# A change to a kernel

A Trainium2 kernel in raw Bass. Each change is traced through the code before it is run; then its result is given, and at the end why.

## The inputs

The reference program's inputs, by name, type and shape:

~~~text
x: float32 [16, 100, 256]
ctx_768: float32 [16, 361, 192]
mask_BxS2_bf1: bool [16, 361]
L0_attn_Wqkv: float32 [768, 256]
L0_attn_bqkv: float32 [768]
L0_attn_Wr: float32 [257, 16]
L0_attn_br: float32 [257]
L0_xattn_W_Q: float32 [256, 256]
L0_xattn_W_K: float32 [192, 256]
L0_xattn_W_V: float32 [192, 256]
L0_xattn_W_O: float32 [256, 256]
L0_xattn_ln_lat_g: float32 [256]
L0_xattn_ln_lat_b: float32 [256]
L0_xattn_ln_in_g: float32 [192]
L0_xattn_ln_in_b: float32 [192]
L0_ffn_U1: float32 [256, 64]
L0_ffn_V1: float32 [64, 1024]
L0_ffn_b1: float32 [1024]
L0_ffn_U2: float32 [1024, 64]
L0_ffn_V2: float32 [64, 256]
L0_ffn_b2: float32 [256]
L1_attn_qkv_w: float32 [768, 256]
L1_attn_qkv_b: float32 [768]
L1_attn_out_w: float32 [256, 256]
L1_attn_out_b: float32 [256]
L1_xattn_Wq: float32 [256, 256]
L1_xattn_Wk: float32 [192, 256]
L1_xattn_Wv: float32 [192, 256]
L1_xattn_Wo: float32 [256, 256]
L1_ffn_router_w: float32 [8, 256]
L1_ffn_router_b: float32 [8]
L1_ffn_w_up: float32 [8, 512, 256]
L1_ffn_w_down: float32 [8, 256, 512]
L1_ffn_shared_w_up: float32 [1, 512, 256]
L1_ffn_shared_w_down: float32 [1, 256, 512]
~~~

## The kernel

This version passes the check below. Parts that the changes do not touch are left out, as marked.

~~~python
from contextlib import ExitStack
import concourse.bass as bass
from concourse import mybir
from concourse.alu_op_type import AluOpType as ALU
ACT = mybir.ActivationFunctionType
AX = mybir.AxisListType.X
F32, BF16, U8 = mybir.dt.float32, mybir.dt.bfloat16, mybir.dt.uint8
F32R = mybir.dt.float32r
B, T, D = 16, 100, 256
S, DC = 361, 192
G = 4
GT = G * T
C = D // 128
CK = DC // 2
JT = [(0, 128), (128, 128), (256, S - 256)]
FF, RANK = 1024, 64
E, F = 8, 512
# ... lines 18 to 22 left out
BIG = 3.3895313892515355e38
EPS = 1e-5
PIECES = [0, 0, 1, 0, 2, 1]
WPIECES = [0, 1, 0, 2, 0, 1]
NSTACK = 16 * len(PIECES)
WSLOTS = 3
# ... lines 29 to 42 stand in the diff
        if name == phase:
            assert i < uses, (ring, phase, i)
            return before + i + 1
        before += uses
    raise KeyError(phase)
S0_STEPS = {(h, s): [(n, 0)] for h in range(4) for s, n in enumerate(("content", "rows"))}
# ... lines 49 to 77 left out
class Self:
    heads, scale, hgs, keys, tiles, lead = 16, 0.25, 4, T, [(0, T)], 2
    def __init__(self, phase, relative, steps, last, then):
        self.p, self.relative, self.steps, self.last, self.then = phase, relative, steps, last, then
class Cross:
    keys, tiles, relative, last = S, JT, False, {}
    def __init__(self, phase, pre, heads, scale, masked, lead, steps):
        self.p, self.pre, self.heads, self.scale, self.masked = phase, pre, heads, scale, masked
        self.hgs, self.lead, self.steps = heads // 4, lead, steps
CROSS1 = Cross("C1", "P1", 8, float(32 ** -0.5), False, 1, C1_STEPS)
CROSS4 = Cross("C4", "P4", 16, 0.25, True, 3, C4_STEPS)
SELF0, SELF3 = Self("S0", True, S0_STEPS, S0_LAST, CROSS1), Self("S3", False, S3_STEPS, S3_LAST, CROSS4)
def beside(L, b, hg, slot):
    found = []
    for name, i in L.steps.get((hg, slot), []):
        if name in ("turn", "keys", "split", "values", "keysb", "mask", "qbd"):
            found += [(name, i, L, b + 1)] if b + 1 < G else []
        elif name in ("stats", "cz", "q"):
            found += [(name, i, L, b + 2)] if b + 2 < G else []
        elif name in ("out", "norm"):
            found += [(name, i, L, b - 1)] if b > 0 else []
        else:
            ahead = 3 if name == "content" else L.lead
            bb, hh = divmod(b * L.hgs + hg + ahead, L.hgs)
            if bb < G:
                found += [(name, 4 * hh + i if name == "head" else hh, L, bb)]
# ... lines 104 to 109 stand in the diff
            return ctx.enter_context(nc.sbuf_tensor(name, shape, dt))
        def sb_both(name, shape):
            with nc.sbuf_tensor(name, shape, F32) as plain:
                pass
            return plain, sb(name + "_r", shape, F32R)
        def sem(name):
            return ctx.enter_context(nc.semaphore(name))
        wqkv = {0: sb("wqkv0", [128, C, 3 * D]), 3: sb("wqkv3", [128, C, 3 * D])}
        bqk = {0: sb("bqk0", [128, 4]), 3: sb("bqk3", [128, 4])}
        bv = {0: sb("bv0", [T, D]), 3: sb("bv3", [T, D])}
# ... lines 120 to 129 left out
        rw, rb = sb("rw", [128, C, E]), sb("rb", [T, E])
# ... lines 131 to 156 left out
        rec = sb("rec", [T, 16])
        o = sb("o", [T, D])
        onT = sb("onT", [128, C, T])
# ... lines 160 to 166 left out
        def region(start, parts, shape, dt):
            size, n = (2 if dt == BF16 else 4), 1
            for s in shape:
                n *= s
            assert start % 4 == 0 and start + n * size <= UNION
            v = (union_r if dt == F32R else union)[0:parts, start // 4:(start + n * size) // 4]
            if dt == BF16:
                v = v.bitcast(dt)
            if len(shape) > 1:
                names = "abcd"[:len(shape)]
                v = v.rearrange(f"p ({' '.join(names)}) -> p {' '.join(names)}",
                                **{k: s for k, s in zip(names, shape)})
            return v
# ... lines 180 to 192 left out
        rowbias = region(26736, T, [2, S], F32)
        colbias = region(29624, 128, [2, 4], F32)
        hid = region(29696, 128, [8, GT], F32)
        ptok = region(0, 128, [GT], F32)
        qtok = region(1600, 128, [GT], F32)
        comb = region(0, T, [12, G, E], F32)
        ctop = region(1536, 128, [GT], F32)
        yT = region(3200, 128, [C, GT], F32)
        wh_slots = [region(6400, 128, [2, 1024], F32R), region(14592, 128, [2, 1024], F32R),
                    qbd_r[:].rearrange("p s n -> p (s n)")[:, 0:2048].rearrange("p (a n) -> p a n", a=2)]
        x_parts = region(22784, 128, [2, C, GT], F32R)
        hid_hi = region(36096, 128, [4, GT], F32R)
        hid_lo = region(29696, 128, [4, GT], F32R)
        masked = sb("masked", [T, 2, S])
        pieces = pT[:, 0].rearrange("p a n -> p (a n)").bitcast(BF16).rearrange("p (s c t) -> p s c t", s=3, c=C)
        rest = pT[:, 1, 0:C, :]
        k0_pieces = pT[:, 2].rearrange("p a n -> p (a n)").bitcast(BF16).rearrange("p (s c t) -> p s c t", s=3, c=C)
        k0_dram = nc.dram_tensor("k0_pieces", (3, D, GT), BF16).ap()
        kp_dram = nc.dram_tensor("k_pieces", (2, 3, D, S), BF16).ap()
        qp_dram = nc.dram_tensor("q_pieces", (3, D, GT), BF16).ap()
        banks = {r: [ctx.enter_context(nc.psum_tensor(f"{r}_{i}", [128, 512], F32)) for i in range(n)]
                 for r, n in DEPTH.items()}
        def bank(ring, n):
            return banks[ring][(n - 1) % DEPTH[ring]]
# ... lines 217 to 221 left out
        def gsem(name):
            s = sem(name)
            group_sems.append(s)
            return s
        full = {r: gsem(f"{r}_full") for r in DEPTH}
        done = {r: gsem(f"{r}_done") for r in DEPTH}
# ... lines 228 to 259 left out
        dve_step, pool_step = gsem("dve_step"), gsem("pool_step")
# ... lines 261 to 289 left out
        def q_operands(L, b, c, dst):
            per = L.heads // C
            m = mask16 if per == 8 else mask32
            return (dst[:, b % 2, c * per * T:(c + 1) * per * T].rearrange("p (h t) -> p h t", h=per),
                    qT[:, c, b * T:(b + 1) * T].unsqueeze(1).broadcast_to([128, per, T]), m[:].unsqueeze(2).broadcast_to([128, per, T]))
        def half(k):
            return experts[:, k // 2 % WSLOTS, k % 2 * 1024:(k % 2 + 1) * 1024]
        def wait_half_used(engine, k):
            e = k // 2
            if k % 2:
                engine.wait_ge(down_used, e + 1)
            else:
                engine.wait_ge(full["pb"], nth("pb", "M5", e * FC + FC - 1))
# ... lines 303 to 312 stand in the diff
                sync.dma_start(z[:], a["x"][0:G].rearrange("b t d -> t b d")).then_inc(x_in, 16)
                sync.dma_start(ident[:], a["ident"]).then_inc(w_const, 16)
                sync.dma_start(wqkv[0][:], a["wqkv0"]).then_inc(w_self0, 16)
                sync.dma_start(bqk[0][:], a["bqk0"]).then_inc(w_self0, 16)
                sync.dma_start(bv[0][:], a["bv0"].partition_broadcast(T)).then_inc(w_self0, 16)
# ... lines 318 to 322 left out
            def _(act):
# ... lines 324 to 338 left out
                act.dma_start(colmask[0:S - 256, 2, :], a["maskT"][256:S, :]).then_inc(w_cross4, 16)
# ... lines 340 to 342 left out
                act.dma_start(rb[:], a["rb"].partition_broadcast(T)).then_inc(w_router, 16)
            @block.vector
            def _(dve):
                nc.vector.memset(negones[:], -1.0).then_inc(made, 1)
                nc.vector.memset(rec[:], 1.0).then_inc(y_out, 1)
# ... lines 348 to 371 left out
                nc.vector.tensor_scalar(r, hb, pick[:, 0:1], None, ALU.mult).then_inc(made, 1)
                dve.wait_ge(made, 12)
                nc.vector.scalar_tensor_tensor(out=r2, in0=mb, scalar=pick[:, 1:2], in1=r, op0=ALU.mult, op1=ALU.add).then_inc(made, 1)
                dve.wait_ge(made, 13)
                nc.vector.scalar_tensor_tensor(out=wstack[:], in0=lb, scalar=pick[:, 2:3], in1=r2, op0=ALU.mult, op1=ALU.add).then_inc(made, 1)
                dve.wait_ge(made, 14)
        with nc.Fori(0, B // G, 1) as g:
            with nc.Block() as block:
                @block.sync
                def _(sync):
                    def load_cT(b):
                        src = a["ctxT"][bass.ds(g * G + b, 1)].rearrange("a d s -> (a d) s")
                        sync.dma_start(cT[:, b % 2, :, :], src.rearrange("(k p) s -> p k s", p=CK)).then_inc(cT_in[b % 2], 16)
# ... lines 385 to 394 left out
                    for b in range(G):
                        if b < 2:
                            sync.wait_ge(full["pa"], nth("pa", "S0", 6))
                        else:
                            sync.wait_ge(full["pk1"], kv_fill(CROSS1, b - 2, "pk1", 0))
                            sync.wait_ge(full["pk0"], kv_fill(CROSS1, b - 2, "pk0", 0))
                        src = a["ctx"][bass.ds(g * G + b, 1)].rearrange("a s d -> (a s) d")
                        sync.dma_start(cx[:, b % 2, 0:2, :], src[0:256, :].rearrange("(j p) d -> p j d", p=128)).then_inc(cx_in[b % 2], 16)
                        sync.dma_start(cx[0:S - 256, b % 2, 2, :], src[256:S, :]).then_inc(cx_in[b % 2], 16)
                    sync.wait_ge(full["pk0"], nth("pk0", "X1", 0))
# ... lines 405 to 411 stand in the diff
                        sync.dma_start(kp_dram[b % 2, 0].rearrange("(c p) k -> p c k", p=128), kxTb[:, b % 2, :, 0:S]).then_inc(k_out, 16)
                        for i in range(2):
                            sync.dma_start(kp_dram[b % 2, 1 + i].rearrange("(c p) k -> p c k", p=128), k_low[:, i]).then_inc(k_out, 16)
                        sync.wait_ge(k_out, 48 * (b + 1))
                        if b > 1:
                            sync.wait_ge(full["pb"], pb_exp(CROSS4, b - 2, 3, 2))
                        for s, piece in enumerate(WPIECES):
                            sync.dma_start(k4stack[16 * s:16 * s + 16, b % 2, :, 0:S], kp_dram[b % 2, piece].rearrange("(h d) k -> d h k", d=16)).then_inc(k4_in[b % 2], 16)
                        if b == 0:
# ... lines 421 to 424 left out
                            for part, (t0, t1) in enumerate(((0, T), (T, GT))):
                                for s, piece in enumerate(PIECES):
                                    sync.dma_start(q4stack[16 * s:16 * s + 16, :, t0:t1], qp_dram[piece].rearrange("(h d) t -> d h t", d=16)[:, :, t0:t1]).then_inc(q4_in[part], 16)
                        if b < 2:
                            sync.wait_ge(full["pk1"], kv_fill(CROSS4, b, "pk1", 2))
                            load_cT(b + 2)
                    sync.wait_ge(full["pb"], pb_exp(CROSS4, G - 1, 3, 2))
# ... lines 432 to 436 left out
                    for b in range(G):
                        sync.wait_ge(ln_done, LN["M5"] + b + 1)
                        sync.dma_start(out[bass.ds(g * G + b, 1)].rearrange("a t d -> (a t) d"), x[:, b, :]).then_inc(y_out, 16)
                @block.tensor
                def _(pe):
                    mm = nc.tensor.matmul
                    def claim(ring, n):
                        if n > DEPTH[ring]:
                            pe.wait_ge(done[ring], n - DEPTH[ring])
                        return bank(ring, n)
# ... lines 447 to 483 left out
                    def turn(L, b):
# ... lines 485 to 492 left out
                    def wait_context(L, b):
                        if L is CROSS1:
                            pe.wait_ge(done["pk0"], kv_fill(L, b, "pk0", 0))
                            pe.wait_ge(done["pk1"], kv_fill(L, b, "pk1", 0))
# ... lines 497 to 508 left out
                    def values(L, b, i):
# ... lines 510 to 550 left out
                    def exp_scores(L, b, hg, j):
# ... lines 552 to 558 left out
                        elif L is CROSS4:
# ... lines 560 to 570 left out
                            last.then_inc(full["pb"], 1)
# ... lines 572 to 580 left out
                        mm(p, negones[:, 0:J], dshift[:, d % 4, :], start=False, stop=True).then_inc(full["pb"], 1)
                    def times_v(L, b, hg):
                        d = hg_of(L, b, hg)
                        slot, p = d % 3, bank("po", 1)
                        if hg == 0:
                            n = nth("po", L.p, b)
                            if n > 1:
                                pe.wait_ge(done["po"], n - 1)
# ... lines 589 to 595 stand in the diff
                            for u in range(4):
                                h = 4 * hg + u
                                if isinstance(L, Self):
                                    v = v16[:, b, h, :]
                                else:
                                    v = vx[0:J, b % 2, j, 32 * h:32 * h + 32]
                                last = mm(p[32 * u:32 * u + 32, hg * T:(hg + 1) * T], v, pT[0:J, slot, j, u * T:(u + 1) * T],
                                          start=(j == 0), stop=(j == last_tile), skip_group_check=True)
                        if L is CROSS1:
                            for j, (j0, J) in enumerate(L.tiles):
                                for u in range(4):
                                    last = mm(p[32 * u:32 * u + 32, (2 + hg) * T:(3 + hg) * T], ones32[0:J, :], pT[0:J, slot, j, u * T:(u + 1) * T],
# ... lines 608 to 635 stand in the diff
                                turn(M, bb)
                            elif name == "keys":
                                keys(M, bb, i)
                            elif name == "values":
                                values(M, bb, i)
                            elif name == "content":
                                content(bb, i)
                            elif name == "rows":
                                rows(M, bb, i)
                            elif name == "head":
# ... lines 646 to 677 left out
                    wait_xT("X0")
# ... lines 679 to 683 left out
                    wait_xT("X1")
# ... lines 685 to 689 left out
                    wait_xT("X2")
                    project_T("pk0", nth("pk0", "F2", 0), u1, 0)
                    pe.wait_ge(done["pk0"], nth("pk0", "F2", 0))
                    NF = FF // 128
                    n_po = nth("po", "F2", 0)
                    for i in range(NF + LAG):
                        if i < NF:
                            n = nth("pb", "F2", i)
                            mm(claim("pb", n)[:, 0:GT], v1[:, i * 128:(i + 1) * 128], ptok, start=True, stop=True).then_inc(full["pb"], 1)
                        if i >= LAG:
# ... lines 700 to 702 left out
                            pe.wait_ge(done["pb"], nth("pb", "F2", f))
                            last = mm(bank("po", 1)[:, 0:GT], u2[:, f, :], hid[:, f, :], start=(f == 0), stop=(f == NF - 1))
                    last.then_inc(full["po"], 1)
                    pe.wait_ge(done["po"], n_po)
                    for b in range(G):
                        p = claim("pa", nth("pa", "F2", b))
                        mm(p[0:T, 0:D], qtok[:, b * T:(b + 1) * T], v2[:], start=True, stop=True).then_inc(full["pa"], 1)
                    pe.wait_ge(w_self3, 96)
                    transpose_x("X3", x, ln_done, [LN["F2"] + b + 1 for b in range(G)], range(G))
                    wait_xT("X3")
                    self_project(3, SELF3)
                    attention(SELF3, 3, "X4", x, ln_done, [LN["S3"] + b + 1 for b in range(G)])
                    transpose_x("X4", x, ln_done, [LN["S3"] + b + 1 for b in range(G)], [3])
                    wait_xT("X4")
                    for i in range(C):
                        project_T(*q_fill(CROSS4, i), wq[4], 128 * i)
                    attention(CROSS4, 4, "X5", x, ln_done, [LN["C4"] + b + 1 for b in range(G)])
# ... lines 720 to 733 stand in the diff
                            e, f = divmod(i, FC)
                            if f == 0:
                                pe.wait_ge(half_lo, 2 * e + 1)
                            p = claim("pb", nth("pb", "M5", i))
                            steps = [(w.rearrange("p (c f) -> p c f", c=C)[:, c, f * 128:(f + 1) * 128], x_parts[:, x, c, :])
# ... lines 739 to 741 left out
                            last.then_inc(full["pb"], 1)
# ... lines 743 to 757 left out
                        if i == FC:
                            pe.wait_ge(comb_made, 1)
                            p = claim("pk0", nth("pk0", "M5", 0))
                            for b in range(G):
                                last = nc.tensor.transpose(p[0:E, b * T:(b + 1) * T], comb[:, 11, b, :], ident[0:T, 0:T])
                            last.then_inc(full["pk0"], 1)
                            pe.wait_ge(done["pk0"], nth("pk0", "M5", 0))
                        if i % FC == 0 and 0 < i < chunks:
                            e = i // FC - 1
                            if e > 0:
                                pe.wait_ge(gated, FC * e)
                            else:
# ... lines 770 to 778 stand in the diff
                @block.scalar
                def _(act):
                    fn = nc.scalar.activation
                    def copy_xT(ph):
                        n = nth("pk0", ph, 0)
                        act.wait_ge(full["pk0"], n)
                        fn(xT[:, 0, :], bank("pk0", n)[:, 0:GT], ACT.Copy).then_inc(done["pk0"], 1)
                    def project_q(L):
                        for c in range(C):
                            ring, n = q_fill(L, c)
                            act.wait_ge(full[ring], n)
                            if L is CROSS4:
                                fn(pieces[:, 0, c, :], bank(ring, n)[:, 0:GT], ACT.Copy).then_inc(q_high, 1)
                            fn(qT[:, c, :], bank(ring, n)[:, 0:GT], ACT.Copy).then_inc(done[ring], 1)
# ... lines 793 to 795 left out
                    def self_project(li, L):
                        for i in range(4):
                            n = nth("pk0", L.p, i)
                            act.wait_ge(full["pk0"], n)
                            dst = (qT if i < C else kT)[:, i % C, :]
                            fn(dst, bank("pk0", n)[:, 0:GT], ACT.Identity, bias=bqk[li][:, i:i + 1]).then_inc(done["pk0"], 1)
                    def steps_beside(L, b, hg, slot):
                        for name, i, M, bb in beside(L, b, hg, slot):
                            if name == "turn":
                                n = kv_fill(M, bb, "pk0", 0)
                                act.wait_ge(full["pk0"], n)
                                fn(cT[:, bb % 2, 0, :], bank("pk0", n)[0:CK, 0:S], ACT.Identity, bias=in_gb[:, 2:3], scale=in_gb[:, 0:1]).then_inc(done["pk0"], 1)
                            elif name == "keys" and M is CROSS4:
# ... lines 809 to 812 left out
                                fn(kxTb[:, bb % 2, i, 0:S], bank("pk0", n)[:, 0:S], ACT.Copy).then_inc(k_high, 1)
                            elif name == "values":
                                J = JT[i][1]
                                n = kv_fill(M, bb, "pk1", (1 if M is CROSS1 else 0) + i)
                                act.wait_ge(full["pk1"], n)
                                src = bank("pk1", n)[0:J, 0:D]
                                if M is CROSS1:
                                    fn(vx[0:J, bb % 2, i, 0:D], src, ACT.Copy).then_inc(done["pk1"], 1)
# ... lines 821 to 824 left out
                            elif name == "split":
                                act.wait_ge(done["pk0"], kv_fill(M, bb, "pk0", i))
                                fn(k_low[:, 0, i, :], k_rest[:, i, :], ACT.Copy).then_inc(k_mid, 1)
                            elif name == "keys":
                                n = kv_fill(M, bb, "pk0", (1 if M is CROSS1 else 0) + i)
                                act.wait_ge(full["pk0"], n)
                                fn(kxT[:, bb % 2, i, :], bank("pk0", n)[:, 0:S], ACT.Copy).then_inc(done["pk0"], 1)
                    def attention(L):
                        for u in range(G * L.hgs):
# ... lines 834 to 837 left out
                            for j, (j0, J) in enumerate(L.tiles):
                                n = pb_exp(L, b, hg, j)
                                act.wait_ge(full["pb"], n)
                                src, dst = bank("pb", n)[0:J, 0:4 * T], pT[0:J, d % 3, j, :]
                                scale = 1.0 if L.relative else L.scale
                                if L is CROSS4:
                                    if hg == 0 and j == 0:
                                        act.wait_ge(bias_made, 3 * b + 3)
                                    fn(dst, src, ACT.Exp, bias=colbias[0:J, b % 2, j:j + 1], scale=scale).then_inc(done["pb"], 1)
                                else:
                                    fn(dst, src, ACT.Exp, scale=scale).then_inc(done["pb"], 1)
# ... lines 849 to 853 left out
                    def heads_out(L, b):
                        act.wait_ge(pv_done, hg_of(L, b, L.hgs - 1) + 1)
                        fn(oT[:].rearrange("p h t -> p (h t)"), bank("po", 1)[:, 0:4 * T], ACT.Copy).then_inc(done["po"], 1)
# ... lines 857 to 864 left out
                    for k in range(1, 13, 2):
                        n = nth("pb", "S0", k // 2)
                        act.wait_ge(full["pb"], n)
                        fn(pos[:, :, 8 * k:8 * k + 8], bank("pb", n)[0:T, :].rearrange("p (i m) -> p m i", i=8), ACT.Copy).then_inc(done["pb"], 1)
# ... lines 869 to 872 left out
                    fn(xT[:, 0, :], bank("pk0", n)[:, 0:GT], ACT.Identity, bias=lat_gb[:, 2:3], scale=lat_gb[:, 0:1]).then_inc(done["pk0"], 1)
# ... lines 874 to 879 left out
                    fn(ptok, bank("pk0", n)[:, 0:GT], ACT.Copy).then_inc(done["pk0"], 1)
                    for i in range(FF // 128):
                        n = nth("pb", "F2", i)
                        act.wait_ge(full["pb"], n)
                        fn(hid[:, i, :], bank("pb", n)[:, 0:GT], ACT.Gelu_apprx_tanh, bias=b1c[:, i:i + 1]).then_inc(done["pb"], 1)
                    act.wait_ge(full["po"], 1)
                    fn(qtok, bank("po", 1)[:, 0:GT], ACT.Identity, bias=one64[:]).then_inc(done["po"], 1)
# ... lines 887 to 895 left out
                    act.wait_ge(done["pk1"], nth("pk1", "X5", 0))
                    act.wait_ge(done["pk0"], nth("pk0", "X5", 0))
# ... lines 898 to 903 left out
                    for i in range(NE * FC + 1):
                        if i < NE * FC:
                            if i == FC + 1:
                                n = nth("pk0", "M5", 0)
                                act.wait_ge(full["pk0"], n)
                                fn(ctop[0:E, :], bank("pk0", n)[0:E, 0:GT], ACT.Copy).then_inc(done["pk0"], 1)
                            n = nth("pb", "M5", i)
                            act.wait_ge(full["pb"], n)
                            fn(hid[:, i % 4, :], bank("pb", n)[:, 0:GT], ACT.Silu).then_inc(done["pb"], 1)
                        if i > 0:
                            if i - 1 < FC:
                                act.wait_ge(done["pb"], nth("pb", "M5", i - 1))
# ... lines 916 to 923 left out
                def _(pool):
# ... lines 925 to 929 left out
                    def q_bf16(L, b):
                        if b > 1:
                            pool.wait_ge(full["pa"], pa_max(L, b - 2, L.heads - 1))
                        else:
                            pool.wait_ge(qbdb_made, QBDB[L.p] + 2)
                        for c in range(C):
                            nc.gpsimd.tensor_tensor(*q_operands(L, b, c, qbdb), ALU.mult).then_inc(qbdb_made, 1)
                    def diagonal_shifts(L, b, hg):
                        d = hg_of(L, b, hg)
                        if d >= 4:
                            for_L, bb, hh = owner(d - 4)
                            pool.wait_ge(full["pb"], pb_exp(for_L, bb, hh, len(for_L.tiles) - 1))
                        pool.wait_ge(done["pa"], pa_max(L, b, 4 * hg + 3 if isinstance(L, Cross) else hg))
                        dst = dshift[:, d % 4, :].rearrange("p (h t) -> p h t", h=4)
                        i3 = ident[0:T, 0:T].unsqueeze(1).broadcast_to([T, 4, T])
                        m = shift[:, b % 2, 4 * hg:4 * hg + 4].unsqueeze(2).broadcast_to([T, 4, T])
                        nc.gpsimd.tensor_tensor(dst, i3, m, ALU.mult).then_inc(dshift_made, 1)
# ... lines 947 to 951 left out
                    def inverse_std(what, b):
# ... lines 953 to 955 left out
                        nc.gpsimd.tensor_scalar(vare[0:P, r % 4, 0:n], mv[0:P, r % 4, 0:n, 1], EPS, None, ALU.add).then_inc(pool_step, 1)
# ... lines 957 to 959 left out
                    def attention(L):
# ... lines 961 to 970 left out
                        for u in range(G * L.hgs):
# ... lines 972 to 988 left out
                            if L is CROSS1 and hg == 0 and b + 1 < G:
                                if b > 0:
                                    pool.wait_ge(full["pb"], pb_exp(L, b - 1, L.hgs - 1, len(L.tiles) - 1))
# ... lines 992 to 1002 left out
                    pool.wait_ge(pv_done, hg_of(CROSS1, G - 1, 1) + 1)
# ... lines 1004 to 1014 left out
                def _(dve):
# ... lines 1016 to 1021 left out
                    def copy_xT(ph):
                        n = nth("pk1", ph, 0)
                        dve.wait_ge(full["pk1"], n)
                        v.tensor_copy(xT[:, 1, :], bank("pk1", n)[:, 0:GT]).then_inc(done["pk1"], 1)
                    def moments(src, what, b):
                        r = ASK[(what, b)]
                        then(v.bn_stats(bn6[0:T, r % 4, :], src))
                        v.bn_aggr(mv[0:T, r % 4, 0, :], bn6[0:T, r % 4, :]).then_inc(var_made, 1)
                    def normalised(dst, src, what, b, signal):
                        r = ASK[(what, b)]
                        dve.wait_ge(rstd_made, r + 1)
                        v.tensor_scalar(dst, src, mv[0:T, r % 4, 0, 0:1], rstd[0:T, r % 4, 0:1], ALU.subtract, ALU.mult).then_inc(signal, 1)
                    def split(src, last_copy, dst, made):
                        dve.wait_ge(done["pk0"], last_copy)
                        then(v.tensor_copy(dst[:, 0], src[:]))
                        then(v.tensor_tensor(rest[:], src[:], dst[:, 0], ALU.subtract))
# ... lines 1038 to 1044 stand in the diff
                        else:
                            ins.then_inc(done[ring], 1)
                            dve.wait_ge(done[ring], ring_n)
                    def sums_and_norms(ph, first):
                        for b in range(G + 1):
                            if b < G:
                                n = nth("pa", ph, first + b)
                                if b > 1:
                                    dve.wait_ge(ln_done, LN[ph] + b - 1)
                                dve.wait_ge(full["pa"], n)
                                add_x(bank("pa", n)[0:T, 0:D], b, n, "pa")
                                moments(y[:, b % 2, :], ph, b)
                            if b > 0:
                                normalised(x[:, b - 1, :], y[:, (b - 1) % 2, :], ph, b - 1, ln_done)
                    def self_values(li, L):
                        for b in range(G):
                            n = nth("pk1", L.p, b)
                            dve.wait_ge(full["pk1"], n)
                            v.tensor_tensor(v16[:, b, :, 0:16], bank("pk1", n)[0:T, 0:D].rearrange("p (h d) -> p h d", h=16),
                                            bv[li][:].rearrange("p (h d) -> p h d", h=16), ALU.add).then_inc(done["pk1"], 1)
# ... lines 1065 to 1079 left out
                    def turned(L, b):
                        n = kv_fill(L, b, "pk1", 0)
                        dve.wait_ge(full["pk1"], n)
                        v.tensor_scalar(cT[:, b % 2, 1, :], bank("pk1", n)[0:CK, 0:S], in_gb[:, 1:2], in_gb[:, 3:4], ALU.mult, ALU.add).then_inc(done["pk1"], 1)
                    def keys_bf16(L, b):
                        dve.wait_ge(done["pk0"], kv_fill(L, b, "pk0", USES["pk0"][L.pre] - 1))
                        v.tensor_copy(kxTb[:, b % 2, :, 0:S], kxT[:, b % 2, :, :]).then_inc(kTb_made, 1)
                    def mask_bias(b, batch):
                        row = rowmask[:, bass.ds(batch * S, S)]
                        v.tensor_scalar(rowbias[:, b % 2, :], row, 1.0, BIG, ALU.subtract, ALU.mult).then_inc(bias_made, 1)
                        for P, j0, j1 in ((128, 0, 2), (S - 256, 2, 3)):
                            col = colmask[0:P, j0:j1, bass.ds(batch, 1)].rearrange("p j a -> p (j a)")
                            v.tensor_scalar(colbias[0:P, b % 2, j0:j1], col, 1.0, BIG * CROSS4.scale, ALU.subtract, ALU.mult).then_inc(bias_made, 1)
                    def q_bf16(L, b, chunks=range(C)):
                        for c in chunks:
# ... lines 1095 to 1097 left out
                            v.tensor_tensor(*q_operands(L, b, c, qbdb), ALU.mult).then_inc(qbdb_made, 1)
# ... lines 1099 to 1104 left out
                    def content(b, hg):
                        n = pa_content(b, hg)
                        dve.wait_ge(full["pa"], n)
                        v.scalar_tensor_tensor(
                            out=s0[:, b % 2, 4 * hg:4 * hg + 4, :], in0=bank("pa", n)[0:T, 0:4 * T].rearrange("p (h t) -> p h t", h=4), scalar=SELF0.scale,
                            in1=pos.rearrange("p (h b) t -> p h b t", b=G)[:, 4 * hg:4 * hg + 4, b, :],
                            op0=ALU.mult, op1=ALU.add).then_inc(done["pa"], 1)
                    def wait_shift(L, b):
                        if b > 1:
                            dve.wait_ge(dshift_made, hg_of(L, b - 2, L.hgs - 1) + 1)
                    def row_maxima(L, b, hg):
# ... lines 1116 to 1119 left out
                        v.tensor_reduce(shift[:, b % 2, 4 * hg:4 * hg + 4], bank("pa", n)[0:T, 0:4 * T].rearrange("p (h t) -> p h t", h=4), AX, ALU.max).then_inc(done["pa"], 1)
                    def head_maxima(L, b, h):
                        if h == 0:
                            wait_shift(L, b)
                            if L.masked:
                                dve.wait_ge(bias_made, 3 * b + 3)
                        n = pa_max(L, b, h)
                        dve.wait_ge(full["pa"], n)
                        src, dst = bank("pa", n)[0:T, 0:S], shift[:, b % 2, h:h + 1]
                        if L.masked:
                            v.tensor_tensor_reduce(masked[:, h % 2, :], src, rowbias[:, b % 2, :], 1.0, -3.4e38, ALU.add, ALU.max, dst).then_inc(done["pa"], 1)
# ... lines 1131 to 1141 stand in the diff
                                heads = p[:, 0:D].rearrange("p (h d) -> p h d", h=H)
                            else:
# ... lines 1144 to 1164 stand in the diff
                    def steps_beside(L, b, hg, slot):
                        for name, i, M, bb in beside(L, b, hg, slot):
                            if name == "turn":
                                turned(M, bb)
                            elif name == "keys" and M is CROSS4:
                                dve.wait_ge(k_high, 2 * bb + i + 1)
                                n = kv_fill(M, bb, "pk0", i)
                                v.tensor_tensor(k_rest[:, i, :], bank("pk0", n)[:, 0:S], kxTb[:, bb % 2, i, 0:S], ALU.subtract).then_inc(done["pk0"], 1)
                            elif name == "split":
# ... lines 1174 to 1187 left out
                            elif name == "q" and M is SELF3:
                                dve.wait_ge(full["pa"], pa_max(M, bb - 2, 3))
                                q_bf16(M, bb)
                            elif name == "qbd":
                                if bb > 1:
                                    dve.wait_ge(full["pb"], pb_exp(M, bb - 2, 3, 0))
                                block_diagonal(M, bb)
                            elif name == "mask":
                                if bb > 1:
                                    dve.wait_ge(done["pb"], pb_exp(M, bb - 2, M.hgs - 1, 2))
# ... lines 1198 to 1202 left out
                    def attention(L):
# ... lines 1204 to 1242 left out
                        if L is SELF0:
# ... lines 1244 to 1249 left out
                            dve.wait_ge(ln_done, LN["C1"])
# ... lines 1251 to 1260 left out
                    for b in range(G):
                        n = nth("pk1", "S0", b)
                        dve.wait_ge(full["pk1"], n)
                        v.tensor_tensor(v16[:, b, :, 0:16], bank("pk1", n)[0:T, 0:D].rearrange("p (h d) -> p h d", h=16),
                                        bv[0][:].rearrange("p (h d) -> p h d", h=16), ALU.add).then_inc(done["pk1"], 1)
# ... lines 1266 to 1268 left out
                    for k in range(0, 13, 2):
# ... lines 1270 to 1272 left out
                        v.tensor_copy(pos[:, :, 8 * k:8 * k + w], bank("pa", n)[0:T, 0:64 * w].rearrange("p (i m) -> p m i", i=w)).then_inc(done["pa"], 1)
                    dve.wait_ge(done["pa"], nth("pa", "S0", 6))
                    dve.wait_ge(done["pb"], nth("pb", "S0", 5))
# ... lines 1276 to 1279 left out
                    v.tensor_scalar(xT[:, 1, :], bank("pk1", n)[:, 0:GT], lat_gb[:, 1:2], lat_gb[:, 3:4], ALU.mult, ALU.add).then_inc(done["pk1"], 1)
# ... lines 1281 to 1286 left out
                    dve.wait_ge(done["pk0"], nth("pk0", "S3", 3))
                    v.tensor_copy(kTb[:], kT[:]).then_inc(kTb_made, 1)
                    attention(SELF3)
                    dve.wait_ge(w_cross4, 112)
                    mask_bias(0, g * G)
                    copy_xT("X4")
                    attention(CROSS4)
                    copy_xT("X5")
                    dve.wait_ge(done["pk0"], nth("pk0", "X5", 0))
                    dve.wait_ge(done["pk1"], nth("pk1", "X5", 0))
# ... lines 1297 to 1311 stand in the diff
                    dve.wait_ge(exp_made, 1)
                    ranks = rank8[:].unsqueeze(1).broadcast_to([T, G, E])
                    def pick_first(src, dst, t):
                        then(v.tensor_reduce(top[:, t:t + 4], src, AX, ALU.max))
                        then(v.tensor_tensor(c[8], src, over_e(top[:, t:t + 4]), ALU.is_equal))
                        then(v.tensor_tensor(c[9], c[8], ranks, ALU.mult))
                        then(v.tensor_reduce(top[:, t + 4:t + 8], c[9], AX, ALU.max))
                        then(v.tensor_tensor(dst, c[9], over_e(top[:, t + 4:t + 8]), ALU.is_equal))
# ... lines 1320 to 1327 left out
                    v.tensor_tensor(c[11], c[7], over_e(top[:, 24:28]), ALU.mult).then_inc(comb_made, 1)
                    for i in range(NE * FC + 1):
                        if FC <= i < NE * FC:
                            e = i // FC - 1
                            if i % FC == 0:
                                dve.wait_ge(full["pk1"], nth("pk1", "M5", e))
                            dve.wait_ge(done["pb"], nth("pb", "M5", i))
                            v.tensor_tensor(hid[:, i % 4, :], hid[:, i % 4, :], bank("pk1", 1)[:, 0:GT], ALU.mult).then_inc(gated, 1)
                        if i > 0:
                            h = hid[:, (i - 1) % 4, :]
# ... lines 1338 to 1347 stand in the diff
            nc.all_engine_barrier()
        nc.sync.wait_ge(y_out, 16 * B + 1)
        nc.sync.wait_ge(x_in, 16 * (B // G + 1))
def kernel(**inputs):
    import numpy as np
# ... lines 1353 to 1355 left out
    i = {k: np.asarray(v) for k, v in inputs.items()}
# ... lines 1357 to 1420 left out
~~~

## The check

Each version is built for the chip and then run in the instruction-level simulator with its race detector on. The run must end, and the outputs must be finite and agree with the reference within bounds. A version can fail by a data race, a semaphore race, a deadlock, NaN or inf, wrong values, a read of memory that it has not written, or a refusal by the build. The simulator fills memory that was never written with NaN and refuses most reads of bytes that still belong to an earlier tile.

## Change 1, to the kernel above

~~~diff
--- before.py
+++ after.py
@@ -29,14 +29,13 @@
 LAG = 3
 USES = {
     "pk0": dict(X0=1, S0=4, P1=3, X1=1, C1=1 + 9, X2=1, F2=1, X3=1, S3=4, P4=2, X4=1, C4=1 + 6, X5=1, M5=1),
-    "pk1": dict(X0=1, S0=4, P1=4, X1=1, C1=1 + 12, X2=1, X3=1, S3=4, P4=3, X4=1, C4=1 + 9, X5=1, M5=E),
-    "pa": dict(S0=7 + 32, C1=32, F2=4, S3=16, C4=64, M5=2 + 4),
+    "pk1": dict(X0=1, S0=4, X1=1, C1=1, X2=1, X3=1, S3=4, X4=1, C4=1, X5=1, M5=E),
+    "pa": dict(S0=7 + 32 + 1, C1=32 + 3, F2=4, S3=16 + 3, C4=64 + 3, M5=1 + 2 + 4),
     "pb": dict(S0=6 + 16, C1=24, F2=8, S3=16, C4=48, M5=NE * FC),
     "po": dict(S0=4, C1=4, F2=1, S3=4, C4=4),
-    "ps": dict(S0=4, C1=12, S3=12, C4=12, M5=1),
     "pv": dict(S0=16, C1=8, S3=16, C4=16),
 }
-DEPTH = {"pa": 2, "pb": 2, "pk0": 1, "pk1": 1, "po": 1, "ps": 1}
+DEPTH = {"pa": 3, "pb": 2, "pk0": 1, "pk1": 1, "po": 1}
 def nth(ring, phase, i):
     before = 0
     for name, uses in USES[ring].items():
@@ -104,6 +103,31 @@
     if b == G - 1:
         found += [(name, i, L.then, 0) for name, i in L.last.get((hg, slot), [])]
     return found
+def side_fills(L):
+    fills = []
+    for u in range(G * L.hgs):
+        for slot in range(len(L.tiles) + 1):
+            for name, i, M, b in beside(L, u // L.hgs, u % L.hgs, slot):
+                if name == "turn":
+                    fills.append(("context", M.p, b, 0))
+                elif name == "values":
+                    fills.append(("context", M.p, b, i + (1 if M is CROSS1 else 0)))
+                elif name == "out":
+                    fills.append(("out", M.p, b, i))
+    return fills
+SIDE = {L.p: (USES["pk1"][L.p], side_fills(L)) for L in (SELF0, CROSS1, SELF3, CROSS4)}
+for phase, (_, fills) in SIDE.items():
+    USES["pk1"][phase] += len(fills)
+def side_fill(*what):
+    for phase, (first, fills) in SIDE.items():
+        if what in fills:
+            return nth("pk1", phase, first + fills.index(what))
+    raise KeyError(what)
+def out_fill(L, b, part):
+    if b < G - 1:
+        return "pk1", side_fill("out", L.p, b, part)
+    parts = 1 if L.relative else 3
+    return "pa", nth("pa", L.p, USES["pa"][L.p] - parts + part)
 def decoder(nc, a, out):
     with ExitStack() as ctx:
         def sb(name, shape, dt=F32):
@@ -303,10 +327,13 @@
         def half_parts(k):
             return wh_slots[k // 2 % WSLOTS][:, k % 2, :], experts_r[:, k // 2 % WSLOTS, k % 2 * 1024:(k % 2 + 1) * 1024]
         def kv_fill(L, b, ring, i):
-            per = USES[ring][L.pre]
+            if ring == "pk1":
+                return side_fill("context", L.p, b, i)
             if b == 0:
                 return nth(ring, L.pre, i)
-            return nth(ring, L.p, 1 + (b - 1) * per + i)
+            return nth(ring, L.p, 1 + (b - 1) * USES[ring][L.pre] + i)
+        def last_values(L, b):
+            return kv_fill(L, b, "pk1", 3 if L is CROSS1 else 2)
         with nc.Block() as block:
             @block.sync
             def _(sync):
@@ -405,7 +432,7 @@
                     sync.wait_ge(full["pk1"], nth("pk1", "X1", 0))
                     sync.dma_start(z[:], a["x"][bass.ds((g + 1) % (B // G) * G, G)].rearrange("b t d -> t b d")).then_inc(x_in, 16)
                     for b in range(2):
-                        sync.wait_ge(full["pk1"], kv_fill(CROSS1, b + 2, "pk1", USES["pk1"]["P1"] - 1))
+                        sync.wait_ge(full["pk1"], last_values(CROSS1, b + 2))
                         load_cT(b)
                     for b in range(G):
                         sync.wait_ge(k_split, 2 * b + 2)
@@ -589,7 +616,7 @@
                             if isinstance(L, Self):
                                 pe.wait_ge(done["pk1"], nth("pk1", L.p, G - 1))
                             else:
-                                pe.wait_ge(done["pk1"], kv_fill(L, b, "pk1", USES["pk1"][L.pre] - 1))
+                                pe.wait_ge(done["pk1"], last_values(L, b))
                         last_tile = len(L.tiles) - 1
                         for j, (j0, J) in enumerate(L.tiles):
                             pe.wait_ge(done["pb"], pb_exp(L, b, hg, j))
@@ -608,28 +635,27 @@
                                               start=(j == 0), stop=(j == last_tile), skip_group_check=True)
                         last.then_inc(pv_done, 1)
                     def epilogue(L, li, b, part):
-                        per = 1 if L.relative else 3
                         if part == 0:
-                            n = nth("ps", L.p, per * b)
-                            p = claim("ps", n)
+                            ring, n = out_fill(L, b, 0)
+                            p = claim(ring, n)
                             pe.wait_ge(done["po"], nth("po", L.p, b))
                             for i in range(4):
                                 last = nc.tensor.transpose(p[0:T, i * 128:(i + 1) * 128], oT[:, i, :], ident[:, :])
-                            last.then_inc(full["ps"], 1)
+                            last.then_inc(full[ring], 1)
                         elif L.relative:
                             return
                         elif part == 1:
-                            n = nth("ps", L.p, per * b + 1)
-                            p = claim("ps", n)
+                            ring, n = out_fill(L, b, 1)
+                            p = claim(ring, n)
                             for c in range(C):
                                 last = nc.tensor.transpose(p[:, c * T:(c + 1) * T], o[:, c * 128:(c + 1) * 128], ident[0:T, 0:T])
-                            last.then_inc(full["ps"], 1)
+                            last.then_inc(full[ring], 1)
                         else:
-                            n = nth("ps", L.p, per * b + 2)
-                            p = claim("ps", n)
+                            ring, n = out_fill(L, b, 2)
+                            p = claim(ring, n)
                             for c in range(C):
                                 last = mm(p[0:T, 0:D], onT[:, c, :], wo[li][:, c, :], start=(c == 0), stop=(c == C - 1))
-                            last.then_inc(full["ps"], 1)
+                            last.then_inc(full[ring], 1)
                     def steps_beside(L, li, b, hg, slot):
                         for name, i, M, bb in beside(L, b, hg, slot):
                             if name == "turn":
@@ -720,14 +746,14 @@
                     pe.wait_ge(w_router, 48)
                     transpose_x("X5", x, ln_done, [LN["C4"] + b + 1 for b in range(G)], [3])
                     wait_xT("X5")
-                    n = nth("ps", "M5", 0)
-                    p = claim("ps", n)
+                    n = nth("pa", "M5", 0)
+                    p = claim("pa", n)
                     for b in range(G):
                         for k in range(C):
                             last = mm(p[0:T, b * E:(b + 1) * E], xT[:, k, b * T:(b + 1) * T], rw[:, k, :], start=(k == 0), stop=(k == C - 1))
-                    last.then_inc(full["ps"], 1)
+                    last.then_inc(full["pa"], 1)
                     pe.wait_ge(x_lo, 1)
-                    yb = [claim("pa", nth("pa", "M5", i)) for i in range(C)]
+                    yb = [claim("pa", nth("pa", "M5", 1 + i)) for i in range(C)]
                     chunks = NE * FC
                     for i in range(chunks + LAG):
                         if i < chunks:
@@ -770,9 +796,9 @@
                                 pe.wait_ge(done["pk1"], nth("pk1", "X5", 0))
                             mm(bank("pk1", 1)[:, 0:GT], sele[:, e, :], ctop, start=True, stop=True).then_inc(full["pk1"], 1)
                     for i in range(C):
-                        pe.wait_ge(done["pa"], nth("pa", "M5", i))
+                        pe.wait_ge(done["pa"], nth("pa", "M5", 1 + i))
                     for b in range(G):
-                        p = claim("pa", nth("pa", "M5", C + b))
+                        p = claim("pa", nth("pa", "M5", 1 + C + b))
                         for c in range(C):
                             last = nc.tensor.transpose(p[0:T, c * 128:(c + 1) * 128], yT[:, c, b * T:(b + 1) * T], ident[:, :])
                         last.then_inc(full["pa"], 1)
@@ -1038,7 +1064,7 @@
                         then(v.tensor_copy(dst[:, 1], rest[:]))
                         v.tensor_tensor(dst[:, 2], rest[:], dst[:, 1], ALU.subtract).then_inc(made, 1)
                         dve.wait_ge(made, 1)
-                    def add_x(src, b, ring_n=None, ring="ps", residual=None):
+                    def add_x(src, b, ring_n=None, ring=None, residual=None):
                         ins = v.tensor_tensor(y[:, b % 2, :], src, (x if residual is None else residual)[:, b, :], ALU.add)
                         if ring_n is None:
                             then(ins)
@@ -1131,11 +1157,10 @@
                         else:
                             v.tensor_reduce(dst, src, AX, ALU.max).then_inc(done["pa"], 1)
                     def epilogue(L, b, part):
-                        per = 1 if L.relative else 3
                         if part == 0:
-                            n = nth("ps", L.p, per * b)
-                            dve.wait_ge(full["ps"], n)
-                            p = bank("ps", n)[0:T, :]
+                            ring, n = out_fill(L, b, 0)
+                            dve.wait_ge(full[ring], n)
+                            p = bank(ring, n)[0:T, :]
                             H = L.heads
                             if L is CROSS1:
                                 sums = p.rearrange("p (i r) -> p i r", r=32)[:, 8:16, 0]
@@ -1144,21 +1169,21 @@
                                 sums = p.rearrange("p (i r) -> p i r", r=32)[:, :, 16]
                                 heads = p.rearrange("p (i r) -> p i r", r=32)[:, :, 0:16]
                             then(v.reciprocal(rec[:, 0:H], sums))
-                            v.tensor_tensor(o[:].rearrange("p (h d) -> p h d", h=H), heads, rec[:, 0:H].unsqueeze(2).broadcast_to([T, H, D // H]), ALU.mult).then_inc(done["ps"], 1)
+                            v.tensor_tensor(o[:].rearrange("p (h d) -> p h d", h=H), heads, rec[:, 0:H].unsqueeze(2).broadcast_to([T, H, D // H]), ALU.mult).then_inc(done[ring], 1)
                             if L.relative:
-                                dve.wait_ge(done["ps"], n)
+                                dve.wait_ge(done[ring], n)
                                 add_x(o[:], b, residual=z)
                                 moments(y[:, b % 2, :], L.p, b)
                         elif L.relative:
                             return
                         elif part == 1:
-                            n = nth("ps", L.p, per * b + 1)
-                            dve.wait_ge(full["ps"], n)
-                            v.tensor_copy(onT[:].rearrange("p c t -> p (c t)"), bank("ps", n)[:, 0:C * T]).then_inc(done["ps"], 1)
+                            ring, n = out_fill(L, b, 1)
+                            dve.wait_ge(full[ring], n)
+                            v.tensor_copy(onT[:].rearrange("p c t -> p (c t)"), bank(ring, n)[:, 0:C * T]).then_inc(done[ring], 1)
                         else:
-                            n = nth("ps", L.p, per * b + 2)
-                            dve.wait_ge(full["ps"], n)
-                            add_x(bank("ps", n)[0:T, 0:D], b, n)
+                            ring, n = out_fill(L, b, 2)
+                            dve.wait_ge(full[ring], n)
+                            add_x(bank(ring, n)[0:T, 0:D], b, n, ring)
                             if L is SELF3:
                                 then(v.tensor_tensor(y[:, b % 2, :], y[:, b % 2, :], bo3[:], ALU.add))
                             moments(y[:, b % 2, :], L.p, b)
@@ -1297,15 +1322,15 @@
                     dve.wait_ge(pv_done, hg_of(CROSS4, G - 1, 3) + 1)
                     dve.wait_ge(x_hi, 1)
                     v.tensor_tensor(x_parts[:, 1], xT[:], x_parts[:, 0].bitcast(F32), ALU.subtract).then_inc(x_lo, 1)
-                    n = nth("ps", "M5", 0)
-                    dve.wait_ge(full["ps"], n)
+                    n = nth("pa", "M5", 0)
+                    dve.wait_ge(full["pa"], n)
                     dve.wait_ge(w_router, 48)
                     c = [comb[:, i, :, :] for i in range(12)]
                     def over_e(ap):
                         return ap.unsqueeze(2).broadcast_to([T, G, E])
-                    v.tensor_tensor(c[0], bank("ps", n)[0:T, 0:G * E].rearrange("p (b e) -> p b e", b=G),
-                                    rb[:].unsqueeze(1).broadcast_to([T, G, E]), ALU.add).then_inc(done["ps"], 1)
-                    dve.wait_ge(done["ps"], n)
+                    v.tensor_tensor(c[0], bank("pa", n)[0:T, 0:G * E].rearrange("p (b e) -> p b e", b=G),
+                                    rb[:].unsqueeze(1).broadcast_to([T, G, E]), ALU.add).then_inc(done["pa"], 1)
+                    dve.wait_ge(done["pa"], n)
                     top = comb[:, 10, :, :].rearrange("p b e -> p (b e)")
                     then(v.tensor_reduce(top[:, 0:4], c[0], AX, ALU.max))
                     v.tensor_tensor(c[1], c[0], over_e(top[:, 0:4]), ALU.subtract).then_inc(logit_made, 1)
@@ -1338,10 +1363,10 @@
                             dve.wait_ge(hid_hi_made, i)
                             v.tensor_tensor(hid_lo[:, (i - 1) % 4, :], h, hid_hi[:, (i - 1) % 4, :].bitcast(F32), ALU.subtract).then_inc(hid_lo_made, 1)
                     for i in range(C):
-                        n = nth("pa", "M5", i)
+                        n = nth("pa", "M5", 1 + i)
                         dve.wait_ge(full["pa"], n)
                         v.tensor_copy(yT[:, i, :], bank("pa", n)[:, 0:GT]).then_inc(done["pa"], 1)
-                    sums_and_norms("M5", C)
+                    sums_and_norms("M5", 1 + C)
             nums = [s.num for s in group_sems]
             assert max(nums) - min(nums) == len(nums) - 1
             nc.gpsimd.sem_clear(range(min(nums), max(nums) + 1))
~~~

### Trace

1. The diff in order.
- `USES`: pk1 loses P1 and P4. S0, C1, S3 and C4 there keep only their base uses. pa gains 1, 3, 3, 3 and 1 uses in S0, C1, S3, C4 and M5. Ring ps goes.
- `DEPTH`: pa goes from 2 to 3 banks, ps is gone.
- `side_fills`, `SIDE`, `side_fill`, `out_fill`: number pk1 fills by walking `beside`. The output fills of batch `G - 1` go to pa.
- `kv_fill`, `last_values`: pk1 indices come from `side_fill`.
- sync `load_cT` wait and the PE wait in `times_v`: the same event under a new number.
- PE `epilogue`: three parts claim `ring, n` from `out_fill`. It touches oT, o, onT and PSUM.
- PE M5: the router goes to pa fill 0, yb to 1 and 2, the final transposes to 3 to 6.
- DVE `add_x`, `epilogue`, router add, yT copies and `sums_and_norms("M5", 1 + C)`: the same renaming.

2. PSUM space. Before: 2+2+1+1+1+1 = 8 banks. After: 3+2+1+1+1 = 8. Each tensor is [128, 512] F32, which is 2 KiB per partition, one bank. The sum fits exactly.

3. Numbering of pk1. S0 begins with 4 self values. SELF0 appends, at b = 3, context fills for CROSS1 batch 0 through `L.last`, and outs for batches 0 to 2. C1 keeps one first use, then 12 context fills and outs for three batches. `Cross.last` is empty, so the missing `then` is never evaluated. The key `("context", M.p, b, i + 1)` for CROSS1 values matches `(1 if M is CROSS1 else 0) + i` in ACT, and "turn" is index 0, which `turned` uses. `last_values` gives 3 for CROSS1 and 2 for CROSS4, equal to the old P1 - 1 = 3 and P4 - 1 = 2. The step tables are left out, so whether SELF0 lists an "out" above part 0 cannot be seen.

4. Can pk1 stick or race with two kinds of users? It has one bank, so `claim` waits for done >= n-1 before each context or output fill, and increments from ACT and DVE cannot overlap: such a fill n+1 does not exist until done reaches n. PE, ACT and DVE walk the same `beside` lists, so the order of consumption follows the order of fill as far as the printed lines show. No circular wait is visible.

5. M5 on pa. Router fill r, yb r+1 and r+2: three different banks modulo 3, so the two long accumulators do not share a bank with the router. Before the transposes PE waits `done["pa"]` for 1 and 2. Then `claim` of r+3 needs done >= r, already true. yT is complete because that wait covers both copies. `sums_and_norms` begins at 1 + C = 3, which is the index PE fills. This closes.

6. What did the removed ring order besides its bank? In `epilogue`, PE part 1 transposes `o[:, c * 128:(c + 1) * 128]`, which DVE writes in part 0 with `.then_inc(done[ring], 1)`. PE part 2 multiplies `onT[:, c, :]`, which DVE writes in part 1. Neither PE part has a wait of its own; only `claim(ring, n)` stands before the read. `claim` waits `done[ring] >= n - DEPTH[ring]`. With ps of depth 1 that was n-1, precisely the DVE write of o, then of onT. The question is whether both new rings still give that.

7. Batches 0 to 2, ring pk1, depth 1. Part 1's fill number lies above part 0's, perhaps with context fills between. `claim` waits done >= n-1, and that is at least part 0's number. The write of o has completed. The same holds for part 2 and onT. This order survives.

8. Batch 3, ring pa, depth 3. Count for C1: pa S0 = 7+32+1 = 40, C1 = 32+3 = 35, so C1 is fills 41 to 75. `out_fill(CROSS1, 3, part)` gives index 32 + part, fills 73, 74, 75.
- Part 0: `claim("pa", 73)` waits done >= 70, then done po, and transposes oT. DVE waits full >= 73, does the reciprocal, then writes o, and only then done reaches 73.
- Part 1: `claim("pa", 74)` waits done >= 71. That was reached by an earlier row maximum. Nothing in the part waits for 73. PE's transposes read o while DVE may still wait for full 73, or be in the reciprocal or the multiply.
- Part 2: `claim("pa", 75)` waits done >= 72, a maximum again; onT is written with the increment to 74. The matmul reads onT unordered with that copy.

9. Could something else order them? full["pa"] tells DVE about PE, not the reverse. The Trainium skill says in its overview that engines run their own instruction streams and synchronize only through semaphores, so issue order on PE says nothing of DVE. The calls for the last batch are in left-out lines of PE's `attention`. Those lines are unchanged; a wait on ps there would no longer find its key, and the printed `epilogue` relied on `claim` alone. A wait for `ln_done` of batch 2, for the next phase's transposes, would concern DVE work before part 0 of batch 3, so it would not cover o either. An unseen wait on another count remains possible but no printed line suggests one.

10. Does SELF0 meet it earlier? There `L.relative` returns from parts 1 and 2, and part 0 reads only oT, guarded by `done["po"]`. SELF0's single pa fill, 40, is safe. CROSS1 is thus the first phase to meet the fault, and SELF3 and CROSS4 repeat it: their last three pa fills also sit in three different banks.

11. Remaining places. `add_x` with `ring=None`: every caller with `ring_n` now passes a ring, so no None lookup. `done["pa"]` is incremented by DVE alone in the printed lines, in queue order, so its waits have one meaning. Operands keep their engines and dtypes; DVE reads one PSUM tensor per instruction as before.

12. Weighing. The read of o in part 1 of CROSS1's last batch (wait 71 where 73 is needed) and the read of onT in part 2 have lost their ordering. The missing edge holds on every schedule, and the race detector should report it before stale values reach an output comparison. Wrong values would be the later effect of the same fault. The forecast is a data race between PE and DVE on o.

Verdict before the run: it fails with a data race (chance of passing: 8 in 100).

### Result

The version failed with a data race.

~~~text
RaceCondition: Single-core race (core 0)
WRITE(o) without proper synchronization with prior op READ(o) which is PE instruction #743, but this WRITE is only synchronized with PE instructions through #740.
Prior Instruction I-1504 :  PE Matmult wait:S[pa_done]>=71 out=[dt.float32@pa_1_set:[[512, 128], [1, 100]]] in=[dt.float32@ident_set:[[128, 100], [1, 100]], dt.float32@o_set:[[256, 100], [1, 128]]] start_tensor_calc=True stop_tensor_calc=True is_transpose=True tile_size=(128, 128) tile_position=(0, 0) 
Current Instruction I-4949 : DVE TensorTensor wait:S[dve_step]>=33 out=[dt.float32@o_set:[[256, 100], [1, 256]]] in=[dt.float32@pa_0_set:[[512, 100], [1, 256]], dt.float32@rec_set:[[16, 100], [1, 8], [0, 32]]] op=AluOpType.mult  update:S[pa_done]++1
~~~

## Trying a fix

Step 8 found this. The PE read of o into pa_1 is CROSS1 fill 74, waiting pa_done>=71; the DVE write, reading pa_0, is fill 73. Part 1 must wait for part 0's done count; part 2 has the same slip on onT and must wait for part 1's.

~~~diff
--- before.py
+++ after.py
@@ -648,4 +648,5 @@
                             ring, n = out_fill(L, b, 1)
                             p = claim(ring, n)
+                            pe.wait_ge(done[ring], out_fill(L, b, 0)[1])
                             for c in range(C):
                                 last = nc.tensor.transpose(p[:, c * T:(c + 1) * T], o[:, c * 128:(c + 1) * 128], ident[0:T, 0:T])
@@ -654,4 +655,5 @@
                             ring, n = out_fill(L, b, 2)
                             p = claim(ring, n)
+                            pe.wait_ge(done[ring], out_fill(L, b, 1)[1])
                             for c in range(C):
                                 last = mm(p[0:T, 0:D], onT[:, c, :], wo[li][:, c, :], start=(c == 0), stop=(c == C - 1))
~~~

For CROSS1's last batch PE now waits for 73 before reading o and 74 before reading onT; SELF3 and CROSS4 gain the same edges. DVE reaches each count from a fill PE issued earlier, so no cycle appears. On pk1 the wait is already implied by claim. No bank or fill count changes. The remaining risk is a second fault in SELF3, CROSS4 or M5, whose step tables are partly left out. Chance of passing: 86 in 100.

The patched version failed with a data race.

~~~text
RaceCondition: Single-core race (core 0)
WRITE(masked) without proper synchronization with prior op WRITE(masked) which is DVE instruction #310, but this WRITE is only synchronized with DVE instructions through #307.
Prior Instruction I-5197 : DVE TENSOR_TENSOR_REDUCE_ADD_MAX wait:S[pa_full]>=99 out=[dt.float32@masked_set:[[722, 100], [1, 361]], dt.float32@shift_set:[[32, 100], [1, 1]]] in=[dt.float32@pa_2_set:[[512, 100], [1, 361]], dt.float32@union_set+6684:[[12800, 100], [1, 361]], -340000000000000000000000000000000000000, 1] isa_opcode=174 verify=True op_name=TENSOR_TENSOR_REDUCE_ADD_MAX rd1_en=True subdim=0 shape=CustomDveShape.TTSS imm2=0.0 row=1 perf_max=0 stateful=False 
[cut]
~~~

### A second try, on top of the first

The first fault is gone; another that it hid now shows. The prior write of masked waits pa_full>=99. Ring pa has 40 + 35 + 4 + 19 = 98 fills before C4, so this is CROSS4's head 0. The message is cut before the current instruction; by `masked[:, h % 2, :]` it is likely head 2, fill 101. PE's `claim` for 101 waited done >= 99 at depth 2, covering that write; `DEPTH` of 3 makes it 98. DVE's wait for full 101 therefore no longer brings the write's completion. The repair must order each head after the write two fills earlier. A wait for done `n - 2` supplies that; a third slot of masked would need SBUF space whose total is not printed. No other printed DVE buffer alternates per pa fill on this credit alone.

~~~diff
--- before.py
+++ after.py
@@ -1156,4 +1156,5 @@
                         src, dst = bank("pa", n)[0:T, 0:S], shift[:, b % 2, h:h + 1]
                         if L.masked:
+                            dve.wait_ge(done["pa"], n - 2)
                             v.tensor_tensor_reduce(masked[:, h % 2, :], src, rowbias[:, b % 2, :], 1.0, -3.4e38, ALU.add, ALU.max, dst).then_inc(done["pa"], 1)
                         else:
~~~

Before head n writes masked, DVE waits for its own increment of fill n - 2, the last user of that slot; the 16 heads of a batch keep the parity across batches. The count comes from work already queued on DVE, so no deadlock arises, and the uncounted increment n - 1 follows in queue order. Banks and space stay as they are. What remains is an unseen place in CROSS4 or M5 that relied on depth 2. Chance of passing: 80 in 100.

The patched version passed the check.

The pass confirms both repairs together on the simulator; it was not run on a chip. The first patch cures the reads of o and onT, though no run tested the onT wait alone. The second gives the check its proof that an earlier write to masked has completed. No printed line reads masked: the maxima go to `dst`, a slice of shift. As far as the printed lines show, this wait therefore changes no result and only satisfies the check, so the second try's "must" holds for the check alone. PE keeps its depth-3 credit, and for heads 0 and 1 of CROSS4's batch 0 no earlier masked write needs it. Its literal `n - 2` must follow the two slots of masked.

## Why change 1 failed

Three buffers, o, onT and masked, lived on a ring's credit. For o and onT the deciding rule comes from the code (what `claim` waits for) and from the Trainium skill's architecture overview, by which engines run in parallel and meet only through semaphores. Before the change ps had depth 1, so the claim waited for the DVE write itself. A chip would be harmed too: PE could transpose the o of an earlier batch or a half-written one.

For masked the check's rule is that a buffer with k slots, one taken by each fill, needs proof that the fill k earlier has completed before its slot is written again. A ring of depth d brings only the completion of the fill d earlier. With two slots and two pa banks the distances were equal; three banks left them one apart. The check counts two writes of one DVE queue as unordered unless a wait or an explicit drain shows that the first has completed. That the later write is head 2's is inferred from the slots and the counts, since the message is cut before it.

The trace in hindsight. The forecast was right, by the true cause. Steps 6 and 8 decided it: `claim` had carried the order of o and onT. The pa counts and the sum of 8 banks in steps 2 and 8 hold when recounted. The result settles step 9's doubt about an unseen wait for o. The onT race, the trace's second fault, is in neither message; the patched version waits for it, but no run tested that wait alone. Steps 3 and 4 leaned on left-out step tables; the pass of the patched version supports them. Step 11 did not test `masked[:, h % 2, :]`, two slots once the claim distance is three. The run of the first patch showed that this form fails by itself once o and onT are ordered.

To carry over. When a ring is deepened, or its uses move to a deeper one, recompute the claim's wait value for every SBUF buffer that leaned on it. A read by another engine needs the increment that marks the operand written, especially for the last batch if it takes another ring; a buffer that takes a slot per fill and has fewer slots than the ring has banks needs another wait or an explicit drain before reuse, unless one already present covers the earlier use.
